# A change to a kernel

A Trainium2 kernel in raw Bass. Each change is traced through the code before it is run; then its result is given, and at the end why.

## The inputs

The reference program's inputs, by name, type and shape:

~~~text
x: float32 [8, 256, 128]
ctx_1024: float32 [8, 256, 128]
mask_BxS_ik0: int32 [8, 256]
mask_Bx1x1xS2_ff0: float32 [8, 1, 1, 256]
L0_ffn_W1: float32 [512, 128]
L0_ffn_b1: float32 [512]
L0_ffn_W2: float32 [128, 512]
L0_ffn_b2: float32 [128]
L1_xattn_Wq: float32 [128, 1024]
L1_xattn_Wkv: float32 [128, 2048]
L1_xattn_Wout: float32 [1024, 128]
L1_xattn_bout: float32 [128]
L1_ffn_bn_gamma: float32 [128]
L1_ffn_bn_beta: float32 [128]
L1_ffn_w_q: float32 [2048, 128]
L1_ffn_keys_p: float32 [8, 32, 2, 128]
L1_ffn_down: float32 [8192, 128]
L1_ffn_up: float32 [8192, 128]
L2_xattn_Wq: float32 [128, 128]
L2_xattn_bq: float32 [128]
L2_xattn_Wk: float32 [128, 128]
L2_xattn_bk: float32 [128]
L2_xattn_Wv: float32 [128, 128]
L2_xattn_bv: float32 [128]
L2_xattn_Wo: float32 [128, 128]
L2_xattn_bo: float32 [128]
L2_ffn_w_red: float32 [128, 16]
L2_ffn_wg: float32 [8, 16]
L2_ffn_W1: float32 [8, 128, 256]
L2_ffn_b1: float32 [8, 256]
L2_ffn_W2: float32 [8, 256, 128]
L2_ffn_b2: float32 [8, 128]
L3_xattn_Wq: float32 [128, 1024]
L3_xattn_Wk: float32 [128, 1024]
L3_xattn_Wv: float32 [128, 1024]
L3_xattn_Wo: float32 [1024, 128]
L3_ffn_gate_w: float32 [8, 128]
L3_ffn_we_gate: float32 [8, 128, 128]
L3_ffn_we_up: float32 [8, 128, 128]
L3_ffn_we_down: float32 [8, 128, 128]
L3_ffn_ws_gate: float32 [256, 128]
L3_ffn_ws_up: float32 [256, 128]
L3_ffn_ws_down: float32 [128, 256]
~~~

## The kernel

This version passes the check below. Parts that the changes do not touch are left out, as marked.

~~~python
from contextlib import ExitStack
import concourse.bass as bass
from concourse import mybir
from concourse.alu_op_type import AluOpType as ALU
ACT = mybir.ActivationFunctionType
AX = mybir.AxisListType.X
F32 = mybir.dt.float32
BF16 = mybir.dt.bfloat16
I32 = mybir.dt.int32
U32 = mybir.dt.uint32
P = 128
D = 128
BATCH, SEQ = 8, 256
TOKENS = BATCH * SEQ
TILES = TOKENS // P
TPB = SEQ // P
HEADS = 16
PAIRS = HEADS // 2
GROUP = 512
GROUPS = TOKENS // GROUP
TPG = GROUP // P
EPS = 1e-5
PENALTY = 1.0e6
# ... lines 24 to 29 stand in the diff
    layer.rinv, layer.norm, layer.tp, layer.pt, layer.av = c["rinv"], c["norm"], c["tp"], c["pt"], c["av"]
# ... lines 31 to 36 stand in the diff
        self.wide = kind in ("rows", "keys")
        self.causal = not self.wide
        self.scale = 1.0 if self.wide else 8 ** -0.5
        self.slabs = PAIRS if self.wide else 1
        take_counts(self, base)
        self.uses = {part: [u for t in range(PAIRS) for slot in "ABC" for u in self.bank_uses(part, t, slot)]
                     for part in ("first", "loop", "last")}
# ... lines 44 to 49 left out
        fills, drains = base["fill"], base["drain"]
        for part, times in (("pre", 1), ("first", 1), ("loop", BATCH - 2), ("last", 1), ("epi", 1)):
            self.fill0[part], self.drain0[part] = fills, drains
            fills += times * len(self.uses[part])
            drains += times * sum(self.drains_of(u) for u in self.uses[part])
        per = dict(scores=2, exp=2, rawmax=2, negmax=2, rinv=2, norm=2, tp=2, pt=1, av=1)
        self.after = {k: base[k] + v * BATCH * PAIRS for k, v in per.items()}
        self.after.update(
# ... lines 58 to 61 left out
            ctx=base["ctx"] + BATCH, xn=base["xn"] + TPB * BATCH, ln=base["ln"] + BATCH,
            stat=base["stat"] + 7 * BATCH, nat=base["nat"] + (BATCH if kind == "raw" else 0),
            stages=base["stages"] + 1, fill=fills, drain=drains)
    def bank_uses(self, part, t, slot):
        before, after = part != "first", part != "last"
# ... lines 67 to 99 left out
    def drained(self, part, b, use, whole=True):
# ... lines 101 to 103 left out
def known_below(g, n):
    return isinstance(g, int) and g < n
def build(nc, w, out, layers):
    with ExitStack() as ctx:
        def sb(name, shape, dt=F32):
            return ctx.enter_context(nc.sbuf_tensor("sb_" + name, shape, dt))
        def sem(name):
            return ctx.enter_context(nc.semaphore(name))
# ... lines 112 to 114 left out
        ident = sb("ident", [P, P])
# ... lines 116 to 120 left out
        mv = sb("mv", [P, TILES, 2])
# ... lines 122 to 126 left out
        rstd = sb("rstd", [P, TILES])
        ntmp = sb("ntmp", [P, TILES])
        ctxT_in = sb("ctxT_in", [P, SEQ])
        ctxT = sb("ctxT", [P, SEQ])
        xn = sb("xn", [P, TPB, D])
        xnT = sb("xnT", [P, SEQ])
        QT = sb("QT", [P, PAIRS, SEQ])
        KM = sb("KM", [P, PAIRS, 2, SEQ])
        VP = sb("VP", [P, TPB, HEADS, P])
        both = sb("both", [P, 4096])
        PR = both[:, 0:2048].rearrange("p (g i h k) -> p g i h k", g=2, i=TPB, h=2)
        PT = both[:, 2048:4096].rearrange("p (g h i q) -> p g h i q", g=2, h=2, i=TPB)
        rawmax = sb("rawmax", [P, 2, TPB, 2])
        negmax = sb("negmax", [P, 2, TPB, 2])
        rowsum = sb("rowsum", [P, 2, TPB, 2])
        rinv = sb("rinv", [P, 2, TPB, 2])
        OT = sb("OT", [P, PAIRS, SEQ])
# ... lines 144 to 149 stand in the diff
        keymask = xn_all[:].rearrange("p a b -> p (a b)")
        WQ1, WK1, WV1 = (sb(n, [P, 1024]) for n in ("WQ1", "WK1", "WV1"))
        WO1 = sb("WO1", [P, PAIRS, D])
# ... lines 153 to 161 stand in the diff
        rowpen_ready = sem("rowpen_ready")
        masked = sem("masked")
        w_in = [sem(f"w_in{i}") for i in range(8)]
        ctx_in, nat_in = sem("ctx_in"), sem("nat_in")
        out_done = sem("out_done")
        setup_done = sem("setup_done")
        zeros_done = sem("zeros_done")
        stage_done = sem("stage_done")
        stat_step = sem("stat_step")
        seed_ready = sem("seed_ready")
        newton_step = sem("newton_step")
        xn_ready = sem("xn_ready")
        ctx_ready = sem("ctx_ready")
# ... lines 175 to 178 left out
        rinv_ready = sem("rinv_ready")
        probs_ready = sem("probs_ready")
        tp_done = sem("tp_done")
        pt_ready = [sem("pt_ready0"), sem("pt_ready1")]
        av_done = sem("av_done")
        ot_ready = sem("ot_ready")
# ... lines 185 to 190 stand in the diff
            dve.tensor_scalar(veps[:, lo:hi], variance, EPS, None, ALU.add).then_inc(stat_step, 1)
            dve.tensor_scalar(vhalf[:, lo:hi], variance, EPS, -0.5, ALU.add, ALU.mult).then_inc(stat_step, 1)
            dve.wait_ge(stat_step, at + 2)
            dve.tensor_scalar(vbits[:, lo:hi], veps[:, lo:hi].bitcast(U32), 1, None,
                              ALU.logical_shift_right).then_inc(stat_step, 1)
            dve.wait_ge(stat_step, at + 3)
            dve.tensor_scalar(rstd[:, lo:hi].bitcast(I32), vbits[:, lo:hi], -1.0, RSQRT_SEED,
                              ALU.mult, ALU.add).then_inc(seed_ready, 1)
        S = dict(
            x=x, xn_all=xn_all, xnT_all=xnT_all, ident=ident, identB=identB, bank=bank, outT=outT, QT=QT, OT=OT,
            both=both, KM=KM, VP=VP, stats=stats, mv=mv, veps=veps, vbits=vbits, rstd=rstd,
            onesB=onesB, w_in=w_in, const_in=const_in, stat_step=stat_step,
            seed_ready=seed_ready, newton_step=newton_step, xn_ready=xn_ready, stage_done=stage_done,
            setup_done=setup_done, seed=seed, own_wait=own_wait)
        zero = {k: 0 for k in ("scores", "exp", "rawmax", "negmax", "rinv", "norm", "tp", "pt", "av", "ot",
                               "km", "qt", "vc", "ctx", "xn", "ln", "stat", "nat", "stages", "fill", "drain")}
# ... lines 207 to 220 stand in the diff
        ffn = feed_forward(nc, ctx, sb, sem, S, w)
        block = ctx.enter_context(nc.Block())
        layer_of = {k: i for i, k in enumerate(kinds)}
        weights = {"rows": (WQ1, WK1, WV1, WO1), "keys": (WQ3, WK3, WV3, WO3), "bias": (WQ2, WK2, WV2, WO2)}
        @block.sync
        def _(sp):
            sp.dma_start(x[:, 0:TPB, :], w["x"][:, 0:TPB, :]).then_inc(x_in, 16)
            sp.dma_start(ctxT_in[:], ctxT_v[:, 0:SEQ]).then_inc(ctx_in, 16)
# ... lines 229 to 232 left out
            ffn.loads(sp, "ffn0")
            sp.dma_start(rowmask[:], w["rowmask"]).then_inc(rowmask_in, 16)
            layer_weights = (
                ("rows", ((WQ1, "WQ1"), (WK1, "WK1"), (WV1, "WV1"), (WO1, "WO1"), (bo1, "bo1"))),
                ("ffn1", ()),
                ("bias", ((WQ2, "WQ2"), (WK2, "WK2"), (WV2, "WV2"), (WO2, "WO2"), (bq2, "bq2"),
                          (bk2, "bk2"), (bo2, "bo2"), (bv2, "bv2"))),
# ... lines 240 to 246 stand in the diff
                    sp.wait_ge(ffn.lnT_done, 3 * GROUPS)
                    sp.dma_start(keymask, w["keymask"].broadcast_to([P, TOKENS])).then_inc(keymask_in, 16)
                with sp.Fori(0, BATCH - 1) as b:
                    sp.wait_ge(ctx_ready, A.ctx + b + 1)
                    sp.dma_start(ctxT_in[:], ctxT_v[:, bass.ts(b + 1, SEQ)]).then_inc(ctx_in, 16)
                    if A.kind == "raw":
                        sp.wait_ge(vc_ready, A.vc + 2 * b + 2)
                        sp.dma_start(ctxN, ctxN_v[b + 1]).then_inc(nat_in, 16)
                if more:
                    sp.wait_ge(ctx_ready, A.ctx + BATCH)
                    sp.dma_start(ctxT_in[:], ctxT_v[:, 0:SEQ]).then_inc(ctx_in, 16)
                if A is layers_attn[0]:
                    for kind, pairs in layer_weights:
                        if kind.startswith("ffn"):
                            ffn.loads(sp, kind)
                        for dst, name in pairs:
                            sp.dma_start(dst[:], w[name]).then_inc(w_in[layer_of[kind]], 16)
            for kind, pairs in layer_weights:
                sp.wait_ge(w_in[layer_of[kind]], 16 * (len(pairs) or ffn.n_loads(kind)))
            sp.wait_ge(w_in[1], 16 * ffn.n_loads("ffn0"))
            sp.wait_ge(rowmask_in, 16)
            if len(plan) > layer_of["keys"]:
                sp.wait_ge(keymask_in, 16)
# ... lines 270 to 284 left out
        def copy_pt(eng, A, b, t, qt):
            g = PAIRS * b + t
            if not known_below(g, 2):
                eng.wait_ge(av_done, A.av + g - 1)
            eng.wait_ge(tp_done, A.tp + 2 * g + qt + 1)
            kts = qt + 1 if A.causal else TPB
            src = bank[4 + qt][:].rearrange("p (h kt q) -> p h kt q", h=2, kt=TPB)[:, :, 0:kts, :]
            dst = PT[:, t % 2, :, 0:kts, qt * P:(qt + 1) * P]
            if pt_engine(A, qt) == "scalar":
                ins = eng.activation(dst, src, ACT.Copy)
            else:
                ins = eng.tensor_copy(dst, src)
            ins.then_inc(pt_ready[qt], 1)
        def pt_engine(A, qt):
            return "scalar" if A.wide and qt == 1 else "vector"
        def attention_tensor(pe, A):
            WQ, WK, WV, WO = weights.get(A.kind, (None,) * 4)
# ... lines 302 to 370 left out
            def transposes(b, t):
                g = PAIRS * b + t
                for qt in range(TPB):
                    pe.wait_ge(probs_ready, A.norm + 2 * g + qt + 1)
                    if not known_below(g, 1):
                        pe.wait_ge(pt_ready[qt], A.pt + g)
                    for h in range(2):
                        for kt in range(qt + 1 if A.causal else TPB):
                            n = h * TPB + kt
                            last = pe.transpose(bank[4 + qt][:, n * P:(n + 1) * P],
                                                PR[:, t % 2, qt, h, kt * P:(kt + 1) * P], ident[:])
                    last.then_inc(tp_done, 1)
            def weighted(part, b, t):
# ... lines 384 to 395 left out
                if A.wide:
                    for kt in range(TPB):
                        for h in range(2):
                            rows = slice(64 * h, 64 * h + 64)
                            last = pe.matmul(bank[6][rows, 0:SEQ], VP[:, kt, 2 * t + h, rows], PT[:, t % 2, h, kt, :],
                                             start=kt == 0, stop=kt == TPB - 1)
                else:
                    rows = slice(32 * (t // 2), 32 * (t // 2) + 32)
# ... lines 404 to 410 left out
            def step(part, b, t):
                g = PAIRS * b + t
                scores(b, t)
                for use in A.bank_uses(part, t, "A"):
                    put(part, b, use)
                if not known_below(g, 2):
                    weighted(part, b if t >= 2 else b - 1, (t - 2) % PAIRS)
                for use in A.bank_uses(part, t, "B"):
                    put(part, b, use)
                if not known_below(g, 1):
                    transposes(b if t >= 1 else b - 1, (t - 1) % PAIRS)
                for use in A.bank_uses(part, t, "C"):
                    put(part, b, use)
            if A.stages:
                pe.wait_ge(stage_done, A.stages)
            else:
                pe.wait_ge(const_in, 16 * 4)
            if A.kind != "raw":
                n = {"rows": 5, "bias": 8, "keys": 4}[A.kind]
                pe.wait_ge(w_in[layer_of[A.kind]], 16 * n)
            pe.wait_ge(zeros_done, A.zeros)
            for use in A.uses["pre"]:
                put("pre", 0, use)
            pe.wait_ge(drain_done, A.drained("pre", 0, "qk1" if A.wide else A.uses["pre"][-1]))
            for t in range(PAIRS):
                step("first", 0, t)
            with pe.Fori(1, BATCH - 1) as b:
                for t in range(PAIRS):
                    step("loop", b, t)
            for t in range(PAIRS):
                step("last", BATCH - 1, t)
            weighted("last", BATCH - 1, PAIRS - 2)
            transposes(BATCH - 1, PAIRS - 1)
# ... lines 444 to 453 stand in the diff
        def attention_scalar(act, A):
            def take(part, b, use):
                if use not in ("ln", "q", "k", "out") and not use.startswith("qk"):
                    return
                act.wait_ge(fill_done, A.fills(part, b, use))
                shared = home(A, part, use)
                if use == "ln":
# ... lines 461 to 463 left out
                    act.activation(dst, shared[:, 0:SEQ], ACT.Copy).then_inc(drain_done, 1)
                elif use == "q":
                    if part != "pre":
                        act.wait_ge(qt_ready, A.qt + b + 1)
                    act.activation(qT_next, shared[:, 0:SEQ], ACT.Identity, bias=bq2[:]).then_inc(drain_done, 1)
                elif use == "k":
                    if part != "pre":
                        act.wait_ge(km_ready, A.km + PAIRS * b + PAIRS)
                    act.activation(kT_all, shared[:, 0:SEQ], ACT.Identity, bias=bk2[:]).then_inc(drain_done, 1)
                elif use.startswith("qk"):
                    act.activation(QT[:, int(use[2:]), :], shared[:, 0:SEQ], ACT.Copy,
                                   scale=64 ** -0.5).then_inc(drain_done, 1)
                    for h in range(2):
                        act.activation(KM[64 * h:64 * h + 64, int(use[2:]), h, :],
                                       shared[64 * h:64 * h + 64, SEQ:2 * SEQ], ACT.Copy).then_inc(drain_done, 1)
                elif use == "out":
                    bias = {"rows": bo1, "bias": bo2}.get(A.kind)
                    if bias is None:
                        act.activation(outT[:, 0:SEQ], shared[:, 0:SEQ], ACT.Copy).then_inc(drain_done, 1)
                    else:
                        act.activation(outT[:, 0:SEQ], shared[:, 0:SEQ], ACT.Identity,
                                       bias=bias[:]).then_inc(drain_done, 1)
# ... lines 486 to 499 left out
            def exps(b, t):
                g = PAIRS * b + t
                for qt in range(TPB):
                    act.wait_ge(negmax_ready, A.negmax + 2 * g + qt + 1)
                    if not known_below(g, 2):
                        act.wait_ge(tp_done, A.tp + 2 * g - 4 + qt + 1)
                    keys = P if A.causal and qt == 0 else SEQ
                    s = bank[2 * (t % 2) + qt][:].rearrange("p (h k) -> p h k", h=2)
                    for h in range(2):
                        last = act.activation(PR[:, t % 2, qt, h, 0:keys], s[:, h, 0:keys], ACT.Exp,
                                              bias=negmax[:, t % 2, qt, h:h + 1], scale=A.scale,
                                              accum_out=rowsum[:, t % 2, qt, h:h + 1])
                    last.then_inc(exp_done, 1)
            def heads_out(part, b, t):
                g = PAIRS * b + t
                if not A.wide and t != PAIRS - 1:
                    return
                act.wait_ge(av_done, A.av + g + 1)
                if A.kind == "raw":
                    act.activation(outT[:, 0:SEQ], bank[6][:, 0:SEQ], ACT.Copy).then_inc(ot_ready, 1)
                else:
                    act.activation(OT[:, t if A.wide else 0, :], bank[6][:, 0:SEQ], ACT.Copy).then_inc(ot_ready, 1)
            def step(part, b, t):
# ... lines 523 to 561 left out
            for t in range(PAIRS):
                step("last", BATCH - 1, t)
            for t in (PAIRS - 2, PAIRS - 1):
                if pt_engine(A, 1) == "scalar":
                    copy_pt(act, A, BATCH - 1, t, 1)
                heads_out("last", BATCH - 1, t)
            for use in A.uses["epi"]:
                take("epi", BATCH, use)
# ... lines 570 to 576 stand in the diff
        def norm_stats(dve, A, b):
            base = A.stat + 7 * b
            for i in range(TPB):
                dve.bn_stats(stats[:, i, :], x[:, TPB * b + i, :]).then_inc(stat_step, 1)
            dve.wait_ge(stat_step, base + 2)
            own_wait(dve)
            for i in range(TPB):
                dve.bn_aggr(mv[:, i, :], stats[:, i, :]).then_inc(stat_step, 1)
            dve.wait_ge(stat_step, base + 4)
            seed(dve, mv[:, 0:TPB, 1], 0, TPB, base + 4)
        def take_context(dve, A, b):
            dve.wait_ge(ctx_in, 16 * (A.ctx + b + 1))
            dve.tensor_copy(ctxT[:], ctxT_in[:]).then_inc(ctx_ready, 1)
# ... lines 590 to 592 left out
        def attention_vector(dve, A, following):
            def normalise(b):
                dve.wait_ge(newton_step, LN_CHAIN * (A.ln + b + 1))
                for i in range(TPB):
                    dve.tensor_scalar(xn[:, i, :], x[:, TPB * b + i, :], mv[:, i, 0:1], rstd[:, i:i + 1],
                                      ALU.subtract, ALU.mult).then_inc(xn_ready, 1)
            def take(part, b, use):
# ... lines 600 to 604 left out
                shared = home(A, part, use)
# ... lines 606 to 616 left out
                elif use == "back":
                    xb = x[:, bass.ds(TPB * (b - 1), TPB), :]
                    last = dve.tensor_tensor(xb, shared[:, 0:SEQ].rearrange("p (i d) -> p i d", i=TPB), xb, ALU.add)
# ... lines 620 to 630 left out
            def maxima(b, t):
# ... lines 632 to 647 left out
            def inverses(b, t, qts=range(TPB)):
                g = PAIRS * b + t
                for qt in qts:
                    dve.wait_ge(exp_done, A.exp + 2 * g + qt + 1)
                    dve.reciprocal(rinv[:, t % 2, qt, :], rowsum[:, t % 2, qt, :]).then_inc(rinv_ready, 1)
# ... lines 653 to 705 left out
            if not A.wide:
                dve.wait_ge(drain_done, A.drained("pre", 0, "ln" if A.kind == "raw" else "q"))
                dve.tensor_copy(QT[:, 0, :], qT_next).then_inc(qt_ready, 1)
# ... lines 709 to 720 left out
            if following:
                dve.wait_ge(drain_done, A.drained("last", BATCH - 1, "back"))
                ffn.early_stats(dve, following)
            for use in A.uses["epi"]:
                take("epi", BATCH, use)
            dve.wait_ge(drain_done, A.after["drain"])
            dve.nop().then_inc(stage_done, 1)
        @block.vector
# ... lines 729 to 735 stand in the diff
        def rsqrt(pool, lo, hi, ln, rounds=range(NEWTON)):
            step = LN_CHAIN * ln
            if 0 in rounds:
                pool.wait_ge(seed_ready, ln + 1)
            y, a = rstd[:, lo:hi], ntmp[:, lo:hi]
            for k in rounds:
                if k:
                    pool.wait_ge(newton_step, step + 4 * k)
                pool.tensor_tensor(a, y, y, ALU.mult).then_inc(newton_step, 1)
                pool.wait_ge(newton_step, step + 4 * k + 1)
                pool.tensor_tensor(a, a, vhalf[:, lo:hi], ALU.mult).then_inc(newton_step, 1)
                pool.wait_ge(newton_step, step + 4 * k + 2)
                pool.tensor_tensor(a, a, c15[:, lo:hi], ALU.add).then_inc(newton_step, 1)
                pool.wait_ge(newton_step, step + 4 * k + 3)
                pool.tensor_tensor(y, y, a, ALU.mult).then_inc(newton_step, 1)
        def attention_pool(pool, A):
            def step(part, b, t):
                g = PAIRS * b + t
                for qt in range(TPB):
                    keys = P if A.causal and qt == 0 else SEQ
                    pool.wait_ge(rinv_ready, A.rinv + 2 * g + qt + 1)
                    p = PR[:, t % 2, qt, :, 0:keys]
                    pool.tensor_tensor(p, p, rinv[:, t % 2, qt, :].unsqueeze(2).broadcast_to([P, 2, keys]),
                                       ALU.mult).then_inc(probs_ready, 1)
                if t < NEWTON and part != "last":
                    rsqrt(pool, 0, TPB, A.ln + b + 1, [t])
            if not A.stages:
                pool.memset(c15[:], 1.5).then_inc(zeros_done, 1)
                pool.wait_ge(zeros_done, 1)
                clear(pool, A)
            rsqrt(pool, 0, TPB, A.ln)
            for t in range(PAIRS):
                step("first", 0, t)
            with pool.Fori(1, BATCH - 1) as b:
                for t in range(PAIRS):
                    step("loop", b, t)
            for t in range(PAIRS):
# ... lines 773 to 787 stand in the diff
        take_counts(self, base)
        self.index = int(kind[3:])
        norms = 3 if kind == "ffn1" else 2
        self.after = dict(base, xn=base["xn"] + TILES, ln=base["ln"] + norms,
                          stat=base["stat"] + 2 * TILES + 6 + (GROUPS + 4 if norms == 3 else 0),
                          stages=base["stages"] + 1)
EARLY = TILES - TPB
# ... lines 795 to 799 left out
def feed_forward(nc, ctx, sb, sem, S, w):
    x, xn_all, xnT_all, ident, identB = (S[n] for n in ("x", "xn_all", "xnT_all", "ident", "identB"))
    bank, outT, QT, OT, both, KM, VP = (S[n] for n in ("bank", "outT", "QT", "OT", "both", "KM", "VP"))
    stats, mv, veps, vbits, rstd = (S[n] for n in ("stats", "mv", "veps", "vbits", "rstd"))
    onesB, w_in, const_in = S["onesB"], S["w_in"], S["const_in"]
    stat_step, seed_ready, newton_step, xn_ready = (S[n] for n in ("stat_step", "seed_ready", "newton_step", "xn_ready"))
    stage_done, setup_done = S["stage_done"], S["setup_done"]
# ... lines 807 to 840 left out
    before = sb("before", [P, P], BF16)
# ... lines 842 to 905 left out
    def early_stats(dve, A):
        tile_stats(dve, 0, EARLY, A.stat)
# ... lines 908 to 1121 left out
        def step(first, last_, i, t):
            pool.wait_ge(sims_ready, i + 1)
            s = sims[:, t % 4, :].rearrange("p (h q k) -> p h q k", h=PK_HEADS, q=2)
            for h in range(PK_HEADS):
                if first > 0 or h >= 4:
                    pool.wait_ge(gated_ready, PK_HEADS * i + h - 3)
                dst = pairsum[:, h % 4, :].rearrange("p (i j) -> p i j", i=NK)
                pool.tensor_tensor(dst, s[:, h, 0, :].unsqueeze(2).broadcast_to([P, NK, NK]),
                                   s[:, h, 1, :].unsqueeze(1).broadcast_to([P, NK, NK]), ALU.add)\
                    .then_inc(sum_ready, 1)
# ... lines 1132 to 1177 left out
        def step(first, last_, i, t):
            if last_ > 0:
                choose(i + 1, t + 1)
            if first > 0:
                mix(i - 1, t - 1)
            dve.wait_ge(best_done, PK_HEADS * i + PK_HEADS)
            for h in range(PK_HEADS):
                dve.wait_ge(sig_ready, PK_HEADS * i + h + 1)
                dve.scalar_tensor_tensor(out=gated[:, h % 4, :], in0=pairsum[:, h % 4, :],
                                         scalar=best[:, t % 2, h, TOPK - 1:TOPK], in1=gated[:, h % 4, :],
                                         op0=ALU.is_ge, op1=ALU.mult).then_inc(gated_ready, 1)
                if h == 3 and first > 0:
                    add_tile(i - 1)
# ... lines 1191 to 1249 left out
        for half_ in range(2):
# ... lines 1251 to 1486 left out
    def pool(pool_, A, rsqrt, clear_next):
        rsqrt(pool_, 0, EARLY, A.ln)
        rsqrt(pool_, EARLY, TILES, A.ln + 1)
        pool_.wait_ge(stage_done, A.stages)
        clear_next()
        if A.kind == "ffn1":
            rsqrt(pool_, 0, 1, A.ln + 2)
            pool1(pool_, A)
    F.early_stats = early_stats
# ... lines 1496 to 1512 left out
def lay_out(np, ml_dtypes, **i):
    bf = ml_dtypes.bfloat16
    c = np.ascontiguousarray
    def col(v, n=1):
        return c(v.reshape(n, -1).T)
# ... lines 1518 to 1524 left out
    ctx = i["ctx_1024"]
    wkv = i["L1_xattn_Wkv"]
    a = dict(
        x=c(i["x"].reshape(TILES, P, D).transpose(1, 0, 2)),
        ctxT=c(ctx.reshape(TOKENS, D).T),
        ctx=c(ctx.reshape(BATCH, TPB, P, D).transpose(0, 2, 1, 3)),
        rowmask=c(i["mask_BxS_ik0"].reshape(TILES, P).T),
        keymask=c(i["mask_Bx1x1xS2_ff0"].reshape(1, TOKENS)),
        ident=np.eye(P, dtype=np.float32), identB=np.eye(P, dtype=np.float32).astype(bf),
        triB=c(np.stack([tri, tri], 1).astype(bf)),
        headmask=c((np.arange(P)[:, None] // 8 == np.arange(HEADS)[None, :]).astype(np.float32)),
# ... lines 1536 to 1542 stand in the diff
        downT=c(i["L1_ffn_down"][:NE_USED].T), up=c(i["L1_ffn_up"][:NE_USED].reshape(CHUNKS, P, D).transpose(1, 0, 2)),
        WQ2=c(i["L2_xattn_Wq"].T), WK2=c(i["L2_xattn_Wk"].T), WV2=c(i["L2_xattn_Wv"].T), WO2=c(i["L2_xattn_Wo"].T),
        bq2=col(i["L2_xattn_bq"]), bk2=col(i["L2_xattn_bk"]), bo2=col(i["L2_xattn_bo"]),
        bv2=c(np.broadcast_to(i["L2_xattn_bv"], (P, D))),
        F1=c(i["L2_ffn_W1"].transpose(1, 0, 2)), f1b=c(i["L2_ffn_b1"].reshape(16, P).T),
        F2=c(i["L2_ffn_W2"].reshape(16, P, D).transpose(1, 0, 2)), b2pad=b2pad,
        wredT=c(i["L2_ffn_w_red"].T), wg=c(i["L2_ffn_wg"]),
        sel=sel.astype(bf), iota8=c(np.broadcast_to(np.arange(8, dtype=np.float32), (P, 8))),
        before=(np.arange(P)[:, None] < np.arange(P)[None, :]).astype(bf),
# ... lines 1552 to 1559 left out
~~~

## The check

Each version is built for the chip and then run in the instruction-level simulator with its race detector on. The run must end, and the outputs must be finite and agree with the reference within bounds. A version can fail by a data race, a semaphore race, a deadlock, NaN or inf, wrong values, a read of memory that it has not written, or a refusal by the build. The simulator fills memory that was never written with NaN and refuses most reads of bytes that still belong to an earlier tile. The race detector takes semaphore waits and drains, with what follows from them, as order. Queue order serves between TensorE's matmuls and transposes, except in the row-tile case below; on another engine it does not order a compute instruction's write after an earlier compute instruction's read, whatever the distance. It also counts as data races, when nothing orders them, two engines on one PSUM bank and 32-partition quadrant, reads included; two matmuls from different row tiles of one tiling mode into one bank and quadrant; and two Pool instructions in which different Q7 cores both read or both write the same 16 partitions, the cores being counted from each operand's start partition. A wait on an engine's compute instruction covers its earlier compute instructions. Most reads of SBUF or PSUM bytes last written under another tensor's name are refused, padding included.

## Change 1, to the kernel above

~~~diff
--- before.py
+++ after.py
@@ -24,6 +24,7 @@
 RSQRT_SEED = float(0x5F3759DF)
 NEWTON = 3
 LN_CHAIN = 4 * NEWTON
+WIDE_LOADS = {"rows": 5, "keys": 4}
 LAYERS = ["raw", "ffn0", "rows", "ffn1", "bias", "ffn2", "keys", "ffn3"]
 def take_counts(layer, c):
     layer.scores, layer.exp, layer.rawmax, layer.negmax = c["scores"], c["exp"], c["rawmax"], c["negmax"]
@@ -31,6 +32,27 @@
     layer.ot, layer.km, layer.qt, layer.vc, layer.ctx = c["ot"], c["km"], c["qt"], c["vc"], c["ctx"]
     layer.xn, layer.ln, layer.stat, layer.nat = c["xn"], c["ln"], c["stat"], c["nat"]
     layer.stages = c["stages"]
+class Wide:
+    USES = {"pre": ("ln", "qk0", "qk1", "v0"),
+            "first": ("qk2", "v1", "qk3", "qk4", "qk5", "v2", "qk6", "v3", "qk7", "ln", "qk0", "qk1", "v0"),
+            "loop": ("qk2", "v1", "qk3", "qk4", "qk5", "out", "v2", "qk6", "v3", "qk7", "ln", "qk0", "qk1", "v0"),
+            "last": ("qk2", "v1", "qk3", "qk4", "qk5", "out", "v2", "qk6", "v3", "qk7"),
+            "epi": ("out",)}
+    TIMES = {"pre": 1, "first": 1, "loop": BATCH - 2, "last": 1, "epi": 1}
+    def __init__(self, kind, base, number):
+        self.kind, self.wide, self.number = kind, True, number
+        take_counts(self, base)
+        self.pairs = number * BATCH * PAIRS
+        per_layer = sum(self.TIMES[p] * len(self.USES[p]) for p in self.USES)
+        self.use0, n = {}, number * per_layer
+        for part in ("pre", "first", "loop", "last", "epi"):
+            self.use0[part] = n
+            n += self.TIMES[part] * len(self.USES[part])
+        self.after = dict(base, ctx=base["ctx"] + BATCH, xn=base["xn"] + TPB * BATCH, ln=base["ln"] + BATCH,
+                          stat=base["stat"] + 7 * BATCH, stages=base["stages"] + 1)
+    def before_use(self, part, b, use):
+        n = self.use0[part] + self.USES[part].index(use)
+        return n + (b - 1) * len(self.USES["loop"]) if part == "loop" else n
 class Attention:
     def __init__(self, kind, base):
         self.kind = kind
@@ -144,6 +166,11 @@
         kT_all = OT[:, 1, :]
         qT_next = OT[:, 2, :]
         ctxN = OT[:, 3, :].rearrange("p (i d) -> p i d", i=TPB)
+        QK = KM
+        PRW = both[:].rearrange("p (g h i k) -> p g h i k", g=4, h=2, i=TPB)
+        PTW = QT[:].rearrange("p a b -> p (a b)").rearrange("p (g h i q) -> p g h i q", g=2, h=2, i=TPB)
+        VW = VP[:].rearrange("p a b c -> p (a b c)")[:, 0:2048].rearrange("p (i n) -> p i n", i=TPB)
+        wneg, wsum, winv = (sb(n, [P, 4, 2, TPB]) for n in ("wneg", "wsum", "winv"))
         outT = sb("outT", [P, GROUP])
         rowmask = sb("rowmask", [P, TILES], I32)
         rowpen = sb("rowpen", [P, TILES])
@@ -153,9 +180,11 @@
         WQ3, WK3, WV3 = (sb(n, [P, 1024]) for n in ("WQ3", "WK3", "WV3"))
         WO3 = sb("WO3", [P, PAIRS, D])
         WQ2, WK2, WV2, WO2 = (sb(n, [P, D]) for n in ("WQ2", "WK2", "WV2", "WO2"))
-        bq2, bk2, bo2, bo1 = (sb(n, [P, 1]) for n in ("bq2", "bk2", "bo2", "bo1"))
+        bq2, bk2, bo2 = (sb(n, [P, 1]) for n in ("bq2", "bk2", "bo2"))
+        bo1 = sb("bo1", [P, D])
         bv2 = sb("bv2", [P, D])
-        bank = [ctx.enter_context(nc.psum_tensor(f"bank{i}", [P, GROUP], F32)) for i in range(8)]
+        psum = ctx.enter_context(nc.psum_tensor("bank", [P, 8 * GROUP], F32))
+        bank = [psum[:, i * GROUP:(i + 1) * GROUP] for i in range(8)]
         x_in, x_rest_in = sem("x_in"), sem("x_rest_in")
         const_in = sem("const_in")
         rowmask_in, keymask_in = sem("rowmask_in"), sem("keymask_in")
@@ -185,6 +214,13 @@
         km_ready = sem("km_ready")
         qt_ready = sem("qt_ready")
         vc_ready = sem("vc_ready")
+        wq_ready = sem("wq_ready")
+        w_scores, w_masked, w_neg, w_exp = sem("w_scores"), sem("w_masked"), sem("w_neg"), sem("w_exp")
+        w_inv, w_norm, w_turned = sem("w_inv"), sem("w_norm"), sem("w_turned")
+        w_pt = [sem("w_pt0"), sem("w_pt1")]
+        w_av, w_ot = sem("w_av"), sem("w_ot")
+        w_fill, w_drain = sem("w_fill"), sem("w_drain")
+        biased = sem("biased")
         def own_wait(dve, cell=0):
             dve.memset(scratch[:, cell:cell + 1], 0.0)
         def seed(dve, variance, lo, hi, at):
@@ -207,14 +243,17 @@
         kinds = LAYERS
         plan, now = [], zero
         for kind in kinds[:layers]:
-            plan.append(Attention(kind, now) if not kind.startswith("ffn") else FeedForward(kind, now))
+            if kind.startswith("ffn"):
+                plan.append(FeedForward(kind, now))
+            elif kind in ("rows", "keys"):
+                plan.append(Wide(kind, now, ("rows", "keys").index(kind)))
+            else:
+                plan.append(Attention(kind, now))
             now = plan[-1].after
-        zeros, narrow = 1, 0
+        zeros = 1
         for A in plan:
             if isinstance(A, Attention):
-                A.narrow = narrow
-                narrow += 0 if A.wide else A.after["rawmax"] - A.rawmax
-                zeros += 2 if A.wide else 1
+                zeros += 1
                 A.zeros = zeros
         ctxT_v = w["ctxT"]
         ctxN_v = w["ctx"]
@@ -240,7 +279,7 @@
                 ("ffn2", ()),
                 ("keys", ((WQ3, "WQ3"), (WK3, "WK3"), (WV3, "WV3"), (WO3, "WO3"))),
                 ("ffn3", ()))
-            layers_attn = [A for A in plan if isinstance(A, Attention)]
+            layers_attn = [A for A in plan if not isinstance(A, FeedForward)]
             for A in layers_attn:
                 more = A is not layers_attn[-1]
                 if A.kind == "keys":
@@ -444,10 +483,292 @@
             weighted("last", BATCH - 1, PAIRS - 1)
             for use in A.uses["epi"]:
                 put("epi", BATCH, use)
+        def wide_parts(eng, step):
+            for t in range(PAIRS):
+                step("first", 0, t)
+            with eng.Fori(1, BATCH - 1) as b:
+                for t in range(PAIRS):
+                    step("loop", b, t)
+            for t in range(PAIRS):
+                step("last", BATCH - 1, t)
+        def back_by(b, t, n):
+            return (b, t - n) if t >= n else (b - 1, t - n + PAIRS)
+        def wide_scores(t):
+            return psum[:, (t % 2) * 2 * GROUP:(t % 2 + 1) * 2 * GROUP].rearrange("p (h i k) -> p h i k", h=2, i=TPB)
+        def wide_tensor(pe, A):
+            WQ, WK, WV, WO = weights[A.kind]
+            def pair(b, t):
+                return A.pairs + PAIRS * b + t
+            def put(part, b, use):
+                shared = bank[7]
+                if not known_below(A.before_use(part, b, use), 1):
+                    pe.wait_ge(w_drain, A.before_use(part, b, use))
+                if use == "ln":
+                    nxt = 0 if part == "pre" else b + 1
+                    pe.wait_ge(xn_ready, A.xn + TPB * nxt + TPB)
+                    for i in range(TPB):
+                        last = pe.transpose(shared[:, i * P:(i + 1) * P], xn[:, i, :], ident[:])
+                elif use.startswith("qk"):
+                    j = int(use[2:])
+                    if j == 0:
+                        pe.wait_ge(ctx_ready, A.ctx + (1 if part == "pre" else b + 2))
+                    pe.matmul(shared[:, 0:SEQ], WQ[:, j * P:(j + 1) * P], xnT[:], start=True, stop=True)
+                    last = pe.matmul(shared[:, SEQ:2 * SEQ], WK[:, j * P:(j + 1) * P], ctxT[:],
+                                     start=True, stop=True)
+                elif use.startswith("v"):
+                    half_, kt = int(use[1:]) // 2, int(use[1:]) % 2
+                    last = pe.matmul(shared[:], ctxT[:, kt * P:(kt + 1) * P],
+                                     WV[:, half_ * GROUP:(half_ + 1) * GROUP], start=True, stop=True)
+                else:
+                    pe.wait_ge(w_ot, A.pairs + PAIRS * b)
+                    for i in range(TPB):
+                        for j in range(PAIRS):
+                            last = pe.matmul(shared[:, i * D:(i + 1) * D], OT[:, j, i * P:(i + 1) * P], WO[:, j, :],
+                                             start=(j == 0), stop=(j == PAIRS - 1))
+                last.then_inc(w_fill, 1)
+            def scores(b, t):
+                g = pair(b, t)
+                if not known_below(g, 2):
+                    pe.wait_ge(w_exp, g - 1)
+                s = wide_scores(t)
+                for i in range(TPB):
+                    for h in range(2):
+                        rows = slice(64 * h, 64 * h + 64)
+                        last = pe.matmul(s[:, h, i, :], QK[rows, t, 0, i * P:(i + 1) * P], QK[rows, t, 1, :],
+                                         start=True, stop=True)
+                last.then_inc(w_scores, 1)
+            def transposes(b, t):
+                g = pair(b, t)
+                for i in range(TPB):
+                    pe.wait_ge(w_norm, 2 * g + i + 1)
+                    if not known_below(g, 1):
+                        pe.wait_ge(w_pt[i], g)
+                    for h in range(2):
+                        for kt in range(TPB):
+                            n = h * TPB + kt
+                            last = pe.transpose(bank[4 + i][:, n * P:(n + 1) * P],
+                                                PRW[:, t % 4, h, i, kt * P:(kt + 1) * P], ident[:])
+                    last.then_inc(w_turned, 1)
+            def weighted(b, t):
+                g = pair(b, t)
+                for i in range(TPB):
+                    pe.wait_ge(w_pt[i], g + 1)
+                if not known_below(g, 1):
+                    pe.wait_ge(w_ot, g)
+                if t % 4 == 0:
+                    half_ = t // 4
+                    part = "first" if isinstance(b, int) and b == 0 else "last" if isinstance(b, int) else "loop"
+                    pe.wait_ge(w_drain, A.before_use(part, b, "v3" if half_ else "v1") + 1)
+                for kt in range(TPB):
+                    for h in range(2):
+                        rows = slice(64 * h, 64 * h + 64)
+                        last = pe.matmul(bank[6][rows, 0:SEQ], VW[:, kt, (2 * t + h) * 64:(2 * t + h + 1) * 64],
+                                         PTW[:, t % 2, h, kt, :], start=kt == 0, stop=kt == TPB - 1)
+                last.then_inc(w_av, 1)
+            def step(part, b, t):
+                more, behind = part != "last", part != "first"
+                scores(b, t)
+                if t < 6:
+                    put(part, b, f"qk{t + 2}")
+                elif more:
+                    put(part, b, f"qk{t - 6}")
+                if t == 3 and behind:
+                    put(part, b, "out")
+                if behind or t >= 3:
+                    weighted(*back_by(b, t, 3))
+                if behind or t >= 2:
+                    transposes(*back_by(b, t, 2))
+                if t == 0:
+                    put(part, b, "v1")
+                if t in (3, 4):
+                    put(part, b, f"v{t - 1}")
+                if t == 5 and more:
+                    put(part, b, "ln")
+                if t == 7 and more:
+                    put(part, b, "v0")
+            pe.wait_ge(stage_done, A.stages)
+            pe.wait_ge(w_in[layer_of[A.kind]], 16 * WIDE_LOADS[A.kind])
+            pe.wait_ge(wq_ready, A.number + 1)
+            for use in A.USES["pre"]:
+                put("pre", 0, use)
+            wide_parts(pe, step)
+            last_b = BATCH - 1
+            weighted(last_b, 5)
+            transposes(last_b, 6)
+            weighted(last_b, 6)
+            transposes(last_b, 7)
+            weighted(last_b, 7)
+            put("epi", BATCH, "out")
+        def wide_scalar(act, A):
+            def take(part, b, use):
+                if not use.startswith("qk"):
+                    return
+                act.wait_ge(w_fill, A.before_use(part, b, use) + 1)
+                j = int(use[2:])
+                if part != "pre":
+                    act.wait_ge(w_scores, A.pairs + PAIRS * b + (j if j < 2 else 0))
+                act.activation(QK[:, j, :, :], bank[7][:].rearrange("p (a n) -> p a n", a=2), ACT.Copy)\
+                   .then_inc(w_drain, 1)
+            def pair(b, t):
+                return A.pairs + PAIRS * b + t
+            def exps(b, t):
+                g = pair(b, t)
+                act.wait_ge(w_neg, g + 1)
+                if not known_below(g, 4):
+                    act.wait_ge(w_turned, 2 * (g - 3))
+                s = wide_scores(t)
+                for i in range(TPB):
+                    for h in range(2):
+                        last = act.activation(PRW[:, t % 4, h, i, :], s[:, h, i, :], ACT.Exp,
+                                              bias=wneg[:, t % 4, h, i:i + 1], accum_out=wsum[:, t % 4, h, i:i + 1])
+                last.then_inc(w_exp, 1)
+            def copy_pt(b, t):
+                g = pair(b, t)
+                if not known_below(g, 2):
+                    act.wait_ge(w_av, g - 1)
+                act.wait_ge(w_turned, 2 * g + 2)
+                act.activation(PTW[:, t % 2, :, :, P:2 * P], bank[5][:].rearrange("p (h i q) -> p h i q", h=2, i=TPB),
+                               ACT.Copy).then_inc(w_pt[1], 1)
+            def heads_out(b, t):
+                act.wait_ge(w_av, pair(b, t) + 1)
+                if t == 0 and not known_below(b, 1):
+                    part = "last" if isinstance(b, int) else "loop"
+                    act.wait_ge(w_fill, A.before_use(part, b, "out") + 1)
+                act.activation(OT[:, t, :], bank[6][:, 0:SEQ], ACT.Copy).then_inc(w_ot, 1)
+            def step(part, b, t):
+                more, behind = part != "last", part != "first"
+                if t < 6:
+                    take(part, b, f"qk{t + 2}")
+                elif more:
+                    take(part, b, f"qk{t - 6}")
+                if behind or t >= 3:
+                    heads_out(*back_by(b, t, 3))
+                if behind or t >= 2:
+                    copy_pt(*back_by(b, t, 2))
+                exps(b, t)
+            act.wait_ge(stage_done, A.stages)
+            for use in A.USES["pre"]:
+                take("pre", 0, use)
+            wide_parts(act, step)
+            last_b = BATCH - 1
+            heads_out(last_b, 5)
+            copy_pt(last_b, 6)
+            heads_out(last_b, 6)
+            copy_pt(last_b, 7)
+            heads_out(last_b, 7)
+        def wide_vector(dve, A, following):
+            def pair(b, t):
+                return A.pairs + PAIRS * b + t
+            def normalise(b):
+                dve.wait_ge(newton_step, LN_CHAIN * (A.ln + b + 1))
+                for i in range(TPB):
+                    dve.tensor_scalar(xn[:, i, :], x[:, TPB * b + i, :], mv[:, i, 0:1], rstd[:, i:i + 1],
+                                      ALU.subtract, ALU.mult).then_inc(xn_ready, 1)
+            def take(part, b, use):
+                dve.wait_ge(w_fill, A.before_use(part, b, use) + 1)
+                if use == "ln":
+                    dve.tensor_copy(xnT[:], bank[7][:, 0:SEQ]).then_inc(w_drain, 1)
+                elif use.startswith("v"):
+                    half_, kt = int(use[1:]) // 2, int(use[1:]) % 2
+                    if part != "pre":
+                        done = PAIRS * b + (4 if use == "v0" else 0)
+                        dve.wait_ge(w_av, A.pairs + done)
+                    dve.tensor_copy(VW[:, kt, half_ * GROUP:(half_ + 1) * GROUP], bank[7][:]).then_inc(w_drain, 1)
+                else:
+                    if A.kind == "rows":
+                        dve.wait_ge(biased, b)
+                    xb = x[:, bass.ds(TPB * (b - 1), TPB), :]
+                    dve.tensor_tensor(xb, bank[7][:, 0:SEQ].rearrange("p (i d) -> p i d", i=TPB), xb, ALU.add)\
+                       .then_inc(w_drain, 1)
+            def maxima(b, t):
+                g = pair(b, t)
+                s = wide_scores(t)
+                if A.kind == "rows":
+                    mask = rowpen[:, bass.ds(TPB * b, TPB)].unsqueeze(1).unsqueeze(3).broadcast_to([P, 2, TPB, SEQ])
+                else:
+                    mask = keymask[:, bass.ds(b * SEQ, SEQ)].unsqueeze(1).unsqueeze(1).broadcast_to([P, 2, TPB, SEQ])
+                dve.wait_ge(w_scores, g + 1)
+                dve.tensor_tensor(s, s, mask, ALU.add).then_inc(w_masked, 1)
+                dve.wait_ge(w_masked, g + 1)
+                dve.tensor_reduce(wneg[:, t % 4], s, AX, ALU.max, negate=True).then_inc(w_neg, 1)
+            def inverses(b, t):
+                g = pair(b, t)
+                dve.wait_ge(w_exp, g + 1)
+                dve.reciprocal(winv[:, t % 4], wsum[:, t % 4]).then_inc(w_inv, 1)
+            def copy_pt(b, t):
+                g = pair(b, t)
+                if not known_below(g, 2):
+                    dve.wait_ge(w_av, g - 1)
+                dve.wait_ge(w_turned, 2 * g + 1)
+                dve.tensor_copy(PTW[:, t % 2, :, :, 0:P], bank[4][:].rearrange("p (h i q) -> p h i q", h=2, i=TPB))\
+                   .then_inc(w_pt[0], 1)
+            def step(part, b, t):
+                more, behind = part != "last", part != "first"
+                if behind or t >= 1:
+                    inverses(*back_by(b, t, 1))
+                maxima(b, t)
+                if t == 0 and more:
+                    norm_stats(dve, A, b + 1)
+                if t == 4 and more:
+                    normalise(b + 1)
+                if t == 3 and behind:
+                    take(part, b, "out")
+                if behind or t >= 2:
+                    copy_pt(*back_by(b, t, 2))
+                if t == 0:
+                    take(part, b, "v1")
+                if t in (3, 4):
+                    take(part, b, f"v{t - 1}")
+                if t == 5 and more:
+                    take(part, b, "ln")
+                    take_context(dve, A, b + 1)
+                if t == 7 and more:
+                    take(part, b, "v0")
+            normalise(0)
+            if A.kind == "rows":
+                dve.wait_ge(rowmask_in, 16)
+                dve.tensor_scalar(rowpen[:], rowmask[:], -1.0, PENALTY, ALU.add, ALU.mult).then_inc(rowpen_ready, 1)
+                dve.wait_ge(rowpen_ready, 1)
+                dve.wait_ge(w_in[layer_of[A.kind]], 16 * WIDE_LOADS[A.kind])
+            else:
+                dve.wait_ge(keymask_in, 16)
+            take("pre", 0, "ln")
+            take("pre", 0, "v0")
+            wide_parts(dve, step)
+            last_b = BATCH - 1
+            inverses(last_b, 7)
+            copy_pt(last_b, 6)
+            copy_pt(last_b, 7)
+            if following:
+                ffn.early_stats(dve, following)
+            take("epi", BATCH, "out")
+            dve.wait_ge(w_drain, A.before_use("epi", BATCH, "out") + 1)
+            dve.nop().then_inc(stage_done, 1)
+        def wide_pool(pool, A):
+            def step(part, b, t):
+                g = A.pairs + PAIRS * b + t
+                pool.wait_ge(w_inv, g + 1)
+                for i in range(TPB):
+                    p = PRW[:, t % 4, :, i, :]
+                    pool.tensor_tensor(p, p, winv[:, t % 4, :, i:i + 1].broadcast_to([P, 2, SEQ]),
+                                       ALU.mult).then_inc(w_norm, 1)
+                if t < NEWTON and part != "last":
+                    rsqrt(pool, 0, TPB, A.ln + b + 1, [t])
+                if t == 3 and A.kind == "rows":
+                    pool.wait_ge(xn_ready, A.xn + TPB * b + TPB)
+                    xb = x[:, bass.ds(TPB * b, TPB), :]
+                    pool.tensor_tensor(xb, xb, bo1[:].unsqueeze(1).broadcast_to([P, TPB, D]), ALU.add)\
+                        .then_inc(biased, 1)
+            rsqrt(pool, 0, TPB, A.ln)
+            if A.kind == "rows":
+                pool.wait_ge(w_in[layer_of[A.kind]], 16 * WIDE_LOADS[A.kind])
+            wide_parts(pool, step)
         @block.tensor
         def _(pe):
             for A in plan:
-                if isinstance(A, Attention):
+                if isinstance(A, Wide):
+                    wide_tensor(pe, A)
+                elif isinstance(A, Attention):
                     attention_tensor(pe, A)
                 else:
                     ffn.tensor(pe, A)
@@ -570,7 +891,9 @@
         @block.scalar
         def _(act):
             for A in plan:
-                if isinstance(A, Attention):
+                if isinstance(A, Wide):
+                    wide_scalar(act, A)
+                elif isinstance(A, Attention):
                     attention_scalar(act, A)
                 else:
                     ffn.scalar(act, A)
@@ -729,7 +1052,9 @@
         def _(dve):
             ffn.setup_vector(dve)
             for A, following in zip(plan, plan[1:] + [None]):
-                if isinstance(A, Attention):
+                if isinstance(A, Wide):
+                    wide_vector(dve, A, following)
+                elif isinstance(A, Attention):
                     attention_vector(dve, A, following)
                 else:
                     ffn.vector(dve, A, lambda: following and start_vector(dve, following))
@@ -773,15 +1098,22 @@
                 step("last", BATCH - 1, t)
         def clear(pool, A):
             pool.memset(VP[:], 0.0).then_inc(zeros_done, 1)
+        def ready_next(pool, A):
             if A.wide:
-                pool.memset(KM[:], 0.0).then_inc(zeros_done, 1)
+                wq = weights[A.kind][0]
+                pool.wait_ge(w_in[layer_of[A.kind]], 16 * WIDE_LOADS[A.kind])
+                pool.tensor_scalar(wq[:], wq[:], 64 ** -0.5, 1.0, ALU.mult, ALU.mult).then_inc(wq_ready, 1)
+            else:
+                clear(pool, A)
         @block.gpsimd
         def _(pool):
             for A, following in zip(plan, plan[1:] + [None]):
-                if isinstance(A, Attention):
+                if isinstance(A, Wide):
+                    wide_pool(pool, A)
+                elif isinstance(A, Attention):
                     attention_pool(pool, A)
                 else:
-                    ffn.pool(pool, A, rsqrt, lambda: following and clear(pool, following))
+                    ffn.pool(pool, A, rsqrt, lambda: following and ready_next(pool, following))
 class FeedForward:
     def __init__(self, kind, base):
         self.kind = kind
@@ -1536,7 +1868,7 @@
         W1T=c(i["L0_ffn_W1"].T), b1c=col(i["L0_ffn_b1"], 4), b2c=col(i["L0_ffn_b2"]),
         W2T=c(i["L0_ffn_W2"].T.reshape(4, P, D).transpose(1, 0, 2).reshape(P, 512)),
         WQ1=c(i["L1_xattn_Wq"]), WK1=c(wkv[:, :1024]), WV1=c(wkv[:, 1024:]),
-        WO1=c(i["L1_xattn_Wout"].reshape(PAIRS, P, D).transpose(1, 0, 2)), bo1=col(i["L1_xattn_bout"]),
+        WO1=c(i["L1_xattn_Wout"].reshape(PAIRS, P, D).transpose(1, 0, 2)), bo1=c(np.broadcast_to(i["L1_xattn_bout"], (P, D))),
         gamma=col(i["L1_ffn_bn_gamma"]), beta=col(i["L1_ffn_bn_beta"]),
         WKQ=c(i["L1_ffn_w_q"].reshape(16, P, D).transpose(1, 0, 2)),
         keysT=c(i["L1_ffn_keys_p"].transpose(3, 0, 2, 1).reshape(P, 512)),
~~~

### Trace

1. Hunks in order.
 - `WIDE_LOADS` and class `Wide`: the use schedule of bank 7, `use0`, `pairs`, and an `after` that leaves the old counters alone.
 - Views: `QK`=KM, `PRW` on `both`, `PTW` on QT, `VW` on VP. New SBUF: `wneg`, `wsum`, `winv`.
 - `bo1` becomes [P, D]. PSUM becomes one tensor cut into eight `bank` slices.
 - New semaphores `wq_ready`, `w_*` and `biased`.
 - The plan uses `Wide`, `A.narrow` goes, and `zeros` counts one per Attention.
 - `layers_attn` is now everything that is not FeedForward.
 - `wide_tensor`, `wide_scalar`, `wide_vector` and `wide_pool`, plus dispatch on four engines.
 - `ready_next` scales WQ instead of clearing. The host broadcasts `bo1`.

2. Counts of bank 7 uses. The part lengths are pre 4, first 13, loop 14, last 10, epi 1, so a layer has 4+13+84+10+1 = 112. For rows, `use0` is pre 0, first 4, loop 17, last 101, epi 111. Does PE's order match `USES`? A loop trip puts qk2, v1 (t=0), qk3, qk4, qk5, out, v2 (t=3), qk6, v3 (t=4), qk7, ln (t=5), qk0, qk1, v0 (t=7). That is the tuple, in order.

3. Views and space. `PRW` takes 4·2·2·256 = 4096 columns, all of `both`. `PTW` takes 2·2·2·256 = 2048 = PAIRS·SEQ. New SBUF is 192 bytes plus 508 for `bo1`; the total cannot be formed from the printed lines. PSUM stays at 8·2 KiB.

4. Do the score matmuls collide? Rows 0-63 and 64-127 are different row tiles. `wide_scores` lays out h outermost, so h=0 writes bank 2(t%2) and h=1 the next bank. Each bank sees one row tile, which meets the Trainium skill's PSUM rule that different row tiles may not share a bank at once. Each output is 256 columns, inside one bank.

5. `zeros`: raw gets 2 and bias gets 3. Pool increments for c15, for raw's `clear`, and for bias's `clear` through `ready_next`: 1, 2, 3. Agreed. Any use of `A.narrow` lies in lines left out; nothing rests on it.

6. The weight scale: Pool waits for `16 * WIDE_LOADS[A.kind]`, multiplies WQ by 0.125 and increments `wq_ready`; PE waits `wq_ready, A.number + 1`. Closed by that wait.

7. The bias on x: Pool waits `xn_ready, A.xn + TPB * b + TPB`, which follows the DVE reads of that batch of x. DVE's "out" waits `biased, b` before adding to batch b-1. Ordered both ways.

8. `ffn.early_stats` now has no wait in front of it. Is the last loop-style "out" write to x (last, t=3) visible? PE's v2 put waits for that drain, its fill is then awaited by DVE's take of v2, and `early_stats` comes after that. Closed through `w_drain` then `w_fill`.

9. OT: PE's "out" waits `w_ot, A.pairs + PAIRS * b`. In trip b at t=3 it needs `heads_out(b-1, 7)`, which ACT issues at t=2 after PE's `weighted(b-1, 7)`, also at t=2. Overwriting `OT[:, 0]` waits for the "out" fill. Both hold.

10. VW reuse on DVE: `done = PAIRS * b + (4 if use == "v0" else 0)`, then `dve.wait_ge(w_av, A.pairs + done)`. Can every such count be reached before PE needs the drain?
 - v0, taken in step (b, 7) for batch b+1: needs 8b+4. `weighted(b, 3)` ran at t=6, so the count is there.
 - v1 in batch 0 of rows: needs 0.
 - v2 in trip 1, t=3: needs 8; `weighted(0, 7)` would have run at t=2.
 - v1 in trip 1, t=0: needs 8. This one needs a run by hand.

11. PE in rows, counting `w_av`. In "first", `weighted` runs at t=3..7 for heads 0..4, so `w_av` = 5. Loop b=1, t=0: `scores(1, 0)`; `put` qk2 (use 17); `weighted(*back_by(1, 0, 3))` = (0, 5), so `w_av` = 6; `transposes(0, 6)`; `put` v1 (use 18), which fills bank 7. At t=1: `scores(1, 1)`, then `put` qk3, whose index is 17+2 = 19. It executes `pe.wait_ge(w_drain, 19)`, which needs v1 drained. `weighted(0, 6)` stands after that put, and `weighted(0, 7)` a step later at t=2.

12. DVE in the same trip, t=0: `inverses(0, 7)`, `maxima(1, 0)`, `norm_stats`, `copy_pt(0, 6)`, then take v1. Its `w_fill` wait is met, then it waits for `w_av` >= 0+8. The value is 6. The only increments of `w_av` are in PE's `weighted`, and PE cannot pass the qk3 put.

13. Could another drain lift `w_drain` to 19? Uses 0..17 give exactly 18. Use 18's drain is the `tensor_copy` into VW behind the DVE wait; ACT's next drain is qk3, which awaits PE's fill of use 19. Nothing else increments it. Could `scores(1, 1)` change this? It waits `w_exp` and at worst holds PE earlier. So PE waits for DVE and DVE for PE, on every schedule.

14. Is the first batch reached without an earlier stop? Batch 0's v1 and v2 waits are 0, and copies and transposes lag two steps behind, with `w_norm` supplied by Pool after `inverses` one step behind. PE, ACT and DVE each only look back, so batch 0 runs through. The QK rewrite of j=0 and j=1 waits for slightly few `w_scores`, but the `w_fill` it awaits comes after those scores on PE. `wsum` and `winv` slots turn over every four pairs behind `w_turned`, which follows `w_norm`. No race found before the stop.

15. Ranking: the certain fault is the v1 wait. It demands all eight heads of the previous batch, though v1 overwrites only half 0, while PE holds the last two heads behind v1's own drain. No build refusal, read of unwritten bytes or data race was found ahead of it in the printed lines. The forecast is a deadlock in the rows layer at batch 1, between `w_av` >= 8 on VectorE and `w_drain` >= 19 on TensorE.

Verdict before the run: it deadlocks (chance of passing: 3 in 100).

### Result

The version deadlocked.

~~~text
DeadlockException: Deadlock detected!
simulate(): machine quiescent with 17 timeline(s) still parked — deadlock:
  Core 0: PE waits for ACT, ACT waits for PE.
  The program has branches, so an instruction said to be still to come may never run.
  Core 0: PE is stuck at I-1240 (Matmult, kernel.py:515): w_drain (Sem155) is 18 and must be >= 19. ACT I-5913 (Activation, kernel.py:610) adds 1 on each pass of its loop, and ACT is stuck in that loop at I-5944; 66 more instructions would add to it.
  Core 0: ACT is stuck at I-5944 (EventSemaphore, just before kernel.py:610): w_fill (Sem154) is 19 and must be >= 20. PE I-1196 (Matmult, kernel.py:516) adds 1 on each pass of its loop, and PE is stuck in that loop at I-1240; 66 more instructions would add to it.
  Core 0: DVE is stuck at I-8939 (TensorCopy, kernel.py:676): w_av (Sem15
~~~

## Trying a fix

Steps 10 to 13 found this: PE needs `w_drain` 19, has 18; ACT needs `w_fill` 20, has 19. DVE's `w_av` wait is cut off; by the code it wants 8 against 6. v1 needs only the previous batch's first four pairs, hence `PAIRS * b - 4` after the first batch.

~~~diff
--- before.py
+++ after.py
@@ -672,5 +672,5 @@
                     half_, kt = int(use[1:]) // 2, int(use[1:]) % 2
                     if part != "pre":
-                        done = PAIRS * b + (4 if use == "v0" else 0)
+                        done = PAIRS * b + (4 if use == "v0" else -4 if use == "v1" and part != "first" else 0)
                         dve.wait_ge(w_av, A.pairs + done)
                     dve.tensor_copy(VW[:, kt, half_ * GROUP:(half_ + 1) * GROUP], bank[7][:]).then_inc(w_drain, 1)
~~~

In rows at batch 1, v1 now waits for `w_av` 4, already reached, so use 18 drains and PE passes to 19. The count still covers every reader of half 0. v2 and v3 keep 8b, reached at t=2; v0 keeps 8b+4, reached at t=6. The first batch keeps its old count, so none is negative. No new storage. The risk is a later fault in the loop, the last batch or the keys layer, which the stop hid. Chance of passing: 77 in 100.

The patched version passed the check.

The pass confirms that the v1 wait was the fault and that the check finds no second one behind it; the patched version was not run on a chip. The patch cures the deadlock, gives up no part of the change and adds no order: `w_av` is already 8b-2 when v1 is filled, and the `w_fill` wait already covers pairs 0 to 3. No other printed wait needs mending.

## Why change 1 failed

The rule is in the code: a wait inside a drain may ask only for a count that the producer reaches before the `put` which awaits that drain. v1 replaces the `kt` = 1 part of half 0, last read by pair 3, so nothing needs pairs 6 and 7. Before the change the wide layers ran through `Attention`, whose PE `step` kept `weighted` two pairs behind; its V drain is left out, so what protected it cannot be read.

A chip would hang too (not run); the Trainium skill's page on debugging hangs names unsatisfiable semaphore waits as a cause.

The trace in hindsight. The forecast was right, by the true cause; steps 11 to 13 decided it.

Two steps miscount the unit waited for. Step 11, "for heads 0..4": `weighted` counts pairs, so these are pairs 0 to 4, ten heads. Step 15, "demands all eight heads", "holds the last two heads": the wait demands eight pairs, which are 16 heads, and pairs 6 and 7 are held. The semaphore values are unaffected.

The remaining counts recompute correctly. Step 14's doubt about too few `w_scores` is harmless, as the step says: the patched version keeps that wait unchanged and passes. Step 5 left `A.narrow` to unprinted lines. Step 1 is too wide in saying that `after` "leaves the old counters alone": it advances `ctx`, `xn`, `ln`, `stat` and `stages` and leaves only the others; nothing in the deadlock rests on it.

To carry over. When one PSUM bank is passed through an in-order list of uses, check for each drain's extra wait that the producer reaches the awaited count before its next `put` or any earlier wait of its own for that drain, running the first steady-state trip by hand with the pipeline lag included.
